# A change to a kernel

A Trainium2 kernel in raw Bass. Each change is traced through the code before it is run; then its result is given, and at the end why.

## The inputs

The reference program's inputs, by name, type and shape:

~~~text
x: float32 [16, 128, 144]
cond_1152: float32 [16, 144]
L0_cond_w_qkv: float32 [144, 432]
L0_cond_b_qkv: float32 [432]
L0_cond_w_proj: float32 [144, 144]
L0_cond_b_proj: float32 [144]
L0_cond_w_fc1: float32 [144, 576]
L0_cond_b_fc1: float32 [576]
L0_cond_w_fc2: float32 [576, 144]
L0_cond_b_fc2: float32 [144]
L0_cond_w_ada: float32 [144, 864]
L0_cond_b_ada: float32 [864]
~~~

## The kernel

This version passes the check below. Parts that the changes do not touch are left out, as marked.

~~~python
from contextlib import ExitStack
import numpy as np
import concourse.bass as bass
from concourse import mybir
F32 = mybir.dt.float32
BF16 = mybir.dt.bfloat16
ACT = mybir.ActivationFunctionType
ALU = mybir.AluOpType
AX = mybir.AxisListType
B, N, D, H = 16, 128, 144, 16
HD = D // H
HID = 4 * D
P = 128
EPS = 1e-6
SCALE = float(HD) ** -0.5
LEFT = D - P
PARTS = 3
SPLIT_ROWS = 6 * LEFT
LROWS = SPLIT_ROWS + PARTS
GB = 2
GT = GB * N
GROUPS = B // GB
QKC = 3
QKR = 2 * D // QKC
PROD_ROWS = PARTS * PARTS * HD
MAX_ROW = 96
SROWS = MAX_ROW + PARTS
QUADS = H // 4
VW = HD + 1
SLOTS = 4
HCH = [(0, 128), (128, 128), (256, 128), (384, 96), (480, 96)]
NCH = len(HCH)
WCOLS = 3 * D + D + HID
C_V, C_P, C_F = 2 * D, 3 * D, 4 * D
BF16_ONES = float(np.array([0x3F803F80], np.uint32).view(np.float32)[0])
SPARE = 128
def build(nc, x, cond, w_all, w_fc2, w_ada, masks, fill, out):
    ctx = ExitStack()
    with ctx:
        def sb(name, shape, dt=F32):
            return ctx.enter_context(nc.sbuf_tensor(name, shape, dt))
        def sem(name):
            return ctx.enter_context(nc.semaphore(name))
        bank = [ctx.enter_context(nc.psum_tensor(f"bank{i}", [P, 512], F32)) for i in range(8)]
        parts_d = nc.dram_tensor("parts_d", [B, PARTS + 2, HD, 2, H, N], BF16, kind="Internal").ap()
        left_d = nc.dram_tensor("left_d", [B, 4 * LEFT], F32, kind="Internal").ap()
        gate_d = nc.dram_tensor("gate_d", [B, 2 * D], F32, kind="Internal").ap()
# ... lines 48 to 91 left out
        qt = sb("qt", [P, SLOTS, H * N], BF16)
        kt = sb("kt", [P, SLOTS, H * N], BF16)
# ... lines 94 to 98 left out
        ex = sb("ex", [P, QUADS, 4 * N])
        ot = sb("ot", [P, QUADS * N])
        rd = sb("rd", [P, H])
        at = sb("at", [P, D])
# ... lines 103 to 110 left out
        passed = sem("passed")
        cond_in, wa_in, wm_in, wrest_in, wl_in, wl2_in, w2_in = (sem(n) for n in (
            "cond_in", "wa_in", "wm_in", "wrest_in", "wl_in", "wl2_in", "w2_in"))
        x_in = [sem(f"x_in{q}") for q in range(4)]
        consts, ident_zero, fill_in, set_by_dve = sem("consts"), sem("ident_zero"), sem("fill_in"), sem("set_by_dve")
        silu_exp, silu_step, silu_ready = sem("silu_exp"), sem("silu_step"), sem("silu_ready")
        ct_turned, ct_copied, ada_done, mod_ready = sem("ct_turned"), sem("ct_copied"), sem("ada_done"), sem("mod_ready")
        rows_ready, bl_in, gates_in = sem("rows_ready"), sem("bl_in"), sem("gates_in")
        left_out, gate_out = sem("left_out"), sem("gate_out")
        wl_step, wl_ready = sem("wl_step"), sem("wl_ready")
        stat_step, mv_ready, ve_ready, rs_ready = sem("stat_step"), sem("mv_ready"), sem("ve_ready"), sem("rs_ready")
        xn_ready = [sem("xn_ready0"), sem("xn_ready2")]
        left_step = [sem("left_step0"), sem("left_step2")]
        left_ready = [sem("left_ready0"), sem("left_ready2")]
        xt_done = [sem("xt_done0"), sem("xt_done2")]
        ht_ready = [sem("ht_ready0"), sem("ht_ready2")]
        hl_ready = [sem("hl_ready0"), sem("hl_ready2")]
        qk_done, hi_ready, rest_ready, mid_ready, lo_ready = (sem(n) for n in (
            "qk_done", "hi_ready", "rest_ready", "mid_ready", "lo_ready"))
        v_done, v_copied, ones_set = sem("v_done"), sem("v_copied"), sem("ones_set")
        parts_out = [sem(f"parts_out{p}") for p in range(2)]
        qk_in, v_in = ([sem(f"{n}{k}") for k in range(SLOTS)] for n in ("qk_in", "v_in"))
        max_in = sem("max_in")
        s_done, max_ready, nm_step, nm_ready = sem("s_done"), sem("max_ready"), sem("nm_step"), sem("nm_ready")
        nmt_done, nmt_copied = sem("nmt_done"), sem("nmt_copied")
        st_done, ex_ready, pv_done, ot_copied = sem("st_done"), sem("ex_ready"), sem("pv_done"), sem("ot_copied")
        on_done, rd_ready, at_ready = sem("on_done"), sem("rd_ready"), sem("at_ready")
        alt_step, alt_ready, att_done, att_copied = sem("alt_step"), sem("alt_ready"), sem("att_done"), sem("att_copied")
        proj_done, pr_ready, x1_ready = sem("proj_done"), sem("pr_ready"), sem("x1_ready")
        st2_done, mv2_ready, ve2_ready, rs2_ready = sem("st2_done"), sem("mv2_ready"), sem("ve2_ready"), sem("rs2_ready")
        f1_done, g_ready, f2_done, fr_ready, y_ready = (sem(n) for n in (
            "f1_done", "g_ready", "f2_done", "fr_ready", "y_ready"))
        y_out = [sem(f"y_out{p}") for p in range(2)]
        block = ctx.enter_context(nc.Block())
        x_tok = x.rearrange("b n d -> n b d")
        out_tok = out.rearrange("b n d -> n b d")
        def head(i, j):
            h = 4 * i + j
            return slice(h * N, (h + 1) * N)
        def units(engine, unit):
            unit(0, 0, 0)
            with engine.Fori(0, B // SLOTS - 1) as it:
                for k in range(SLOTS):
                    unit(SLOTS * it + 1 + k, 1 + k, it)
            for k in range(SLOTS - 1):
                unit(B - SLOTS + 1 + k, 1 + k, B // SLOTS - 1)
        def ahead(u, n):
            return not isinstance(u, int) or u + n < B
        @block.sync
        def _(sp):
            for s in (*parts_out, *y_out):
                sp.sem_inc(s, SPARE)
            sp.dma_start(cs[:, :], cond).then_inc(cond_in, 16)
            sp.dma_start(wa[:, :], w_ada[0:P, :]).then_inc(wa_in, 16)
            sp.dma_start(wal[:, :], w_ada[P:D + 1, :]).then_inc(wa_in, 16)
            def x_load(q):
                sp.dma_start(xs[:, 4 * q:4 * q + 4, :], x_tok[:, 4 * q:4 * q + 4, :]).then_inc(x_in[q], 16)
            def left_rows_load(lo, hi, sem_in):
                lrows, brow, n = w_all[P:D, lo:hi], w_all[D:D + 1, lo:hi], hi - lo
                sp.dma_start(wlf[0:SPLIT_ROWS, lo:hi], bass.AP(tensor=lrows.tensor, offset=lrows.offset,
                             ap=[[0, 6], [WCOLS, LEFT], [1, n]])).then_inc(sem_in, 16)
                sp.dma_start(wlf[SPLIT_ROWS:LROWS, lo:hi], bass.AP(tensor=brow.tensor, offset=brow.offset,
                             ap=[[0, PARTS], [1, n]])).then_inc(sem_in, 16)
            x_load(0)
            sp.dma_start(msk[:, :], masks).then_inc(wl_in, 16)
            left_rows_load(0, C_P, wl_in)
            sp.dma_start(wm[:, 0:C_P], w_all[0:P, 0:C_P]).then_inc(wm_in, 16)
            x_load(1)
            sp.wait_ge(rows_ready, 2)
# ... lines 180 to 182 left out
            sp.wait_ge(left_out, 16)
            sp.dma_start(bl[:, :, :], bass.AP(tensor=left_d.tensor, offset=left_d.offset,
                         ap=[[0, P], [1, B * 4 * LEFT]])).then_inc(bl_in, 16)
            for tile, rows in ((kt, SROWS - PROD_ROWS), (qt, MAX_ROW - PROD_ROWS)):
                sp.dma_start(tile[PROD_ROWS:PROD_ROWS + rows, :, :].bitcast(F32), bass.AP(tensor=fill.tensor,
                             offset=fill.offset, ap=[[H * N // 2, rows], [0, SLOTS], [1, H * N // 2]])).then_inc(fill_in, 16)
            sp.wait_ge(rows_ready, 3)
            sp.dma_start(gate_d, gate_r[:, :]).then_inc(gate_out, 16)
            left_rows_load(C_P, WCOLS, wl2_in)
            sp.dma_start(wm[:, C_P:WCOLS], w_all[0:P, C_P:WCOLS]).then_inc(wrest_in, 16)
            sp.wait_ge(gate_out, 16)
            sp.dma_start(gates[:, :, :], bass.AP(tensor=gate_d.tensor, offset=gate_d.offset,
                         ap=[[0, P], [1, B * 2 * D]])).then_inc(gates_in, 16)
            sp.dma_start(w2[:, 0:3, :], w_fc2[0:3 * P, :].rearrange("(c p) n -> p c n", p=P)).then_inc(w2_in, 16)
            sp.dma_start(w2[0:96, 3, :], w_fc2[HCH[3][0]:HCH[4][0], :]).then_inc(w2_in, 16)
            sp.dma_start(w2[0:97, 4, :], w_fc2[HCH[4][0]:HID + 1, :]).then_inc(w2_in, 16)
            def parts_store(g, p):
                sp.wait_ge(lo_ready, QKC * (g + 1) + SPARE)
                for b in range(GB):
                    dst = parts_d[bass.ds(g * GB + b, 1)].rearrange("o l (c e) a h t -> (e a h) (o l c) t", c=QKC)
                    src = qkp[:, p, :, :, b * N:(b + 1) * N].rearrange("p l c t -> p (l c) t")
                    sp.dma_start(dst[:, 0:PARTS * QKC], src).then_inc(parts_out[p], 16)
                    sp.dma_start(dst[:, PARTS * QKC:(PARTS + 2) * QKC], src[:, 0:2 * QKC]).then_inc(parts_out[p], 16)
            with sp.Fori(0, GROUPS // 2) as i:
                for p in range(2):
                    parts_store(2 * i + p, p)
            def qk_load(b, slot):
                k = parts_d[bass.ds(b, 1), 0:PARTS, :, 1].rearrange("o l d h t -> (o l d) (h t)")
                q = parts_d[bass.ds(b, 1), 0:PARTS, :, 0].rearrange("o l d h t -> (o l d) (h t)")
                row, block_of = 2 * H * N, HD * 2 * H * N
                for tile, a, rot in ((kt, k, 0), (qt, q, block_of)):
                    src = bass.AP(tensor=a.tensor, offset=a.offset, ap=[[row, PARTS * HD], [rot, PARTS], [1, H * N]])
                    sp.dma_start(tile[0:PROD_ROWS, slot, :], src).then_inc(qk_in[slot], 16)
            def v_load(b, slot):
                sp.dma_start(vt[:, slot], v_all[:, bass.ds(b, 1)].rearrange("p o h w -> p (o h) w")).then_inc(v_in[slot], 16)
            def max_load(b, slot):
                sp.wait_ge(nmt_copied, b + 1)
                sp.dma_start(qt[MAX_ROW:SROWS, slot, :], nmt[:, :]).then_inc(max_in, 16)
            for p in range(2):
                sp.wait_ge(parts_out[p], SPARE + 64 * GROUPS // 2)
            sp.wait_ge(fill_in, 32)
            for b in range(3):
                qk_load(b, b)
            sp.wait_ge(v_copied, SPARE + GROUPS)
            for b in range(2):
                v_load(b, b)
            max_load(0, 0)
            def attention_loads(u, k, it):
                if ahead(u, 3):
                    sp.wait_ge(st_done, 4 * u + SPARE)
                    sp.sem_inc(passed, 1)
                    qk_load(u + 3, (k + 3) % SLOTS)
                if ahead(u, 1):
                    max_load(u + 1, (k + 1) % SLOTS)
                if ahead(u, 2):
                    sp.wait_ge(pv_done, 4 * (u - 1) + SPARE)
                    sp.sem_inc(passed, 1)
                    v_load(u + 2, (k + 2) % SLOTS)
            units(sp, attention_loads)
            with sp.Fori(0, GROUPS // 2) as i:
                for p in range(2):
                    g = 2 * i + p
                    sp.wait_ge(y_ready, GB * (g + 1) + SPARE)
                    sp.dma_start(out_tok[:, bass.ds(g * GB, GB), :], yo[:, p]).then_inc(y_out[p], 16)
            for p in range(2):
                sp.wait_ge(y_out[p], SPARE + 16 * GROUPS // 2)
        @block.gpsimd
        def _(pool):
# ... lines 251 to 265 left out
            def rstd(q):
                c = slice(4 * q, 4 * q + 4)
                pool.wait_ge(mv_ready, 4 * q + 4)
                nc.gpsimd.tensor_scalar(ve[:, c], mv[:, c, 1], EPS, None, ALU.add).then_inc(ve_ready, 1)
                pool.wait_ge(ve_ready, q + 1)
                nc.gpsimd.tensor_tensor(rs[:, c], ve[:, c], mhalf[:, c], ALU.pow).then_inc(rs_ready, 1)
            rstd(0)
            rstd(1)
            def left_parts(ph, g, p):
# ... lines 275 to 277 left out
                L = lt[:, p, :, 0:SPLIT_ROWS].rearrange("p b (r w) -> p b r w", w=LEFT)
                a1 = L[:, :, 0]
                def times(v, r):
                    return v[:, :, None, :].to_broadcast([P, GB, r, LEFT])
# ... lines 282 to 298 left out
            def pool_phase0(g, p):
                pool.wait_ge(xt_done[0], g + 1)
                left_parts(0, g + 2, p)
# ... lines 302 to 317 left out
            def residual(n):
                pool.wait_ge(pr_ready, n + 1 + SPARE)
                nc.gpsimd.tensor_tensor(x1[:, bass.ds(n, 1)].rearrange("p o d -> p (o d)"), pr[:, :],
                                        xs[:, bass.ds(n, 1)].rearrange("p o d -> p (o d)"), ALU.add).then_inc(x1_ready, 1)
            def pool_attention(u, k, it):
                if isinstance(u, int) and u == 0:
                    return
                alt_parts(at[:, P:D], u - 1)
                residual(u - 1)
# ... lines 327 to 329 left out
            def rstd2(g, p):
                pool.wait_ge(mv2_ready, GB * (g + 1))
                nc.gpsimd.tensor_tensor(ve2[:, p], mv2[:, p, :, 1], epsilon[:, :], ALU.add).then_inc(ve2_ready, 1)
                pool.wait_ge(ve2_ready, g + 1)
                nc.gpsimd.tensor_tensor(rs2[:, p], ve2[:, p], mhalf[:, 0:GB], ALU.pow).then_inc(rs2_ready, 1)
            def residual2(it, p):
                g = 2 * it + p
                for b in range(GB):
                    pool.wait_ge(fr_ready, GB * g + b + 1 + SPARE)
                    pool.wait_ge(y_out[p], 16 * it + SPARE)
                    nc.gpsimd.tensor_tensor(yo[:, p, b], fr[:, p, b],
                                            x1[:, bass.ds(g * GB + b, 1)].rearrange("p o d -> p (o d)"),
                                            ALU.add).then_inc(y_ready, 1)
            for g in range(2):
                rstd2(g, g)
                left_parts(1, g, g)
            with pool.Fori(0, GROUPS // 2 - 1) as i:
                for p in range(2):
                    g = 2 * i + p
# ... lines 349 to 352 left out
            for p in range(2):
                residual2(GROUPS // 2 - 1, p)
        @block.scalar
        def _(act):
            for s in (v_copied, ex_ready, ot_copied, att_copied, g_ready):
                act.sem_inc(s, SPARE)
            act.wait_ge(cond_in, 16)
            nc.scalar.activation(ce[:, :], cs[:, :], ACT.Exp, scale=-1.0).then_inc(silu_exp, 1)
            act.wait_ge(ada_done, 2)
            for q in range(4):
                nc.scalar.activation(mod[:, q, :], bank[2][:, q * B:(q + 1) * B], ACT.Copy, bias=float(q % 2))\
                    .then_inc(mod_ready, 1)
            def modulate(ph, g, p):
                act.wait_ge(xt_done[ph], g + 1)
                for b in range(GB):
                    s = bass.ds(g * GB + b, 1)
                    ins = nc.scalar.activation(ht[:, p, b * N:(b + 1) * N], bank[0][:, b * N:(b + 1) * N], ACT.Identity,
                                               bias=mod[:, 2 * ph, s], scale=mod[:, 2 * ph + 1, s])
                    ins.then_inc(ht_ready[ph], 1)
            act.wait_ge(mod_ready, 4)
            modulate(0, 0, 0)
            def act_phase0(it, p, last):
                g = 2 * it + p
                if not last:
                    modulate(0, g + 1, 1 - p)
                act.wait_ge(parts_out[p], 64 * it + SPARE)
                for c in range(QKC):
                    act.wait_ge(qk_done, QKC * g + c + 1)
                    nc.scalar.activation(qkp[:, p, 0, c, :], bank[2 + c][0:QKR, 0:GT], ACT.Copy).then_inc(hi_ready, 1)
                act.wait_ge(v_done, g + 1)
                nc.scalar.activation(v_all[:, bass.ds(g * GB, GB), :, 0:HD].rearrange("p b h d -> p (b h) d"),
                                     bank[5][:, 0:GB * D].rearrange("p (k d) -> p k d", d=HD),
                                     ACT.Copy).then_inc(v_copied, 1)
                for c in range(QKC):
                    act.wait_ge(rest_ready, QKC * g + c + 1 + SPARE)
                    nc.scalar.activation(qkp[:, p, 1, c, :], qkr[:, p, c, :], ACT.Copy).then_inc(mid_ready, 1)
            with act.Fori(0, GROUPS // 2 - 1) as i:
                for p in range(2):
                    act_phase0(i, p, False)
            act_phase0(GROUPS // 2 - 1, 0, False)
            act_phase0(GROUPS // 2 - 1, 1, True)
            def nmt_copy(b):
                act.wait_ge(nmt_done, b + 1)
                nc.scalar.activation(nmt[:, :], bank[6][0:PARTS * H, 2 * N:2 * N + N // 2].bitcast(BF16), ACT.Copy)\
                    .then_inc(nmt_copied, 1)
            nmt_copy(0)
            def att_copy(n):
                act.wait_ge(att_done, 2 * n + 1 + SPARE)
                act.wait_ge(proj_done, n + SPARE)
                nc.scalar.activation(att[:, :], bank[6][:, 0:N], ACT.Copy).then_inc(att_copied, 1)
                act.wait_ge(att_done, 2 * (n + 1) + SPARE)
                nc.scalar.activation(atl[:, :], bank[7][0:LROWS, 2 * N:2 * N + N // 2].bitcast(BF16), ACT.Copy)\
                    .then_inc(att_copied, 1)
            def act_attention(u, k, it):
                for i in range(QUADS):
                    act.wait_ge(st_done, QUADS * u + i + 1 + SPARE)
                    act.wait_ge(pv_done, QUADS * (u - 1) + i + 1 + SPARE)
                    nc.scalar.activation(ex[:, i, :], bank[2 + i % 2][:, :], ACT.Exp, scale=SCALE).then_inc(ex_ready, 1)
                    if i == 1 and ahead(u, 1):
                        act.wait_ge(max_in, 16 * (u + 1))
                        nmt_copy(u + 1)
                if not (isinstance(u, int) and u == 0):
                    att_copy(u - 1)
                act.wait_ge(pv_done, QUADS * (u + 1) + SPARE)
                act.wait_ge(on_done, u + SPARE)
                nc.scalar.activation(ot[:, :], bank[4][:, :], ACT.Copy).then_inc(ot_copied, 1)
            units(act, act_attention)
            att_copy(B - 1)
            modulate(1, 0, 0)
            def act_mlp(g, p, last):
                for c, (_, m) in enumerate(HCH):
                    act.wait_ge(f1_done, NCH * g + c + 1)
                    act.wait_ge(f2_done, GB * (g - 1) + SPARE)
                    nc.scalar.activation(hg[0:m, p, c, :], bank[2 + c % 4][0:m, 0:GT], ACT.Gelu_apprx_tanh)\
                        .then_inc(g_ready, 1)
                    if c == 2 and not last:
                        modulate(1, g + 1, 1 - p)
# ... lines 430 to 435 left out
        def _(dve):
# ... lines 437 to 450 left out
            def statistics(q):
                dve.wait_ge(x_in[q], 16)
                for b in range(4 * q, 4 * q + 4):
                    nc.vector.bn_stats(st[:, b, :], xs[:, b, :]).then_inc(stat_step, 1)
                for b in range(4 * q, 4 * q + 4):
                    dve.wait_ge(stat_step, b + 1)
                    nc.vector.bn_aggr(mv[:, b, :], st[:, b, :]).then_inc(mv_ready, 1)
# ... lines 458 to 463 left out
            statistics(1)
            def weight_parts(n, lo, hi):
                c = slice(lo, hi)
                nc.vector.tensor_copy(wlb[:, c], wlf[:, c]).then_inc(wl_step, 1)
                dve.wait_ge(wl_step, 3 * n + 1)
                nc.vector.scalar_tensor_tensor(out=wlr[:, c], in0=wlb[:, c], scalar=msk[:, 0:1], in1=wlf[:, c],
                                               op0=ALU.mult, op1=ALU.add).then_inc(wl_step, 1)
                dve.wait_ge(wl_step, 3 * n + 2)
                nc.vector.tensor_copy(wlb[:, c], wlr[:, c]).then_inc(wl_step, 1)
                dve.wait_ge(wl_step, 3 * n + 3)
                nc.vector.scalar_tensor_tensor(out=wl[:, c], in0=wlb[:, c], scalar=msk[:, 1:2], in1=wlr[:, c],
                                               op0=ALU.mult, op1=ALU.add).then_inc(wl_ready, 1)
            def normalise(ph, g, p):
                for b in range(GB):
                    s = bass.ds(g * GB + b, 1)
                    src = (xs, x1)[ph][:, s].rearrange("p o d -> p (o d)")
                    mean = mv[:, s, 0] if ph == 0 else mv2[:, p, b, 0:1]
                    rstd = rs[:, s] if ph == 0 else rs2[:, p, b:b + 1]
                    ins = nc.vector.tensor_scalar(xn[:, p, b, :], src, mean, rstd, ALU.subtract, ALU.mult)
                ins.then_inc(xn_ready[ph], 1)
            def left_copy(ph, g, p):
                dve.wait_ge(xt_done[ph], g + 1)
                nc.vector.tensor_copy(hl[:, p, :], bank[1][0:LROWS, 0:GT // 2].bitcast(BF16)).then_inc(hl_ready[ph], 1)
# ... lines 487 to 489 left out
            dve.wait_ge(wl_in, 48)
            weight_parts(0, 0, C_P)
            dve.wait_ge(ada_done, 3)
            nc.vector.tensor_copy(gate_r[:, :], bank[7][0:B, 0:2 * D]).then_inc(rows_ready, 1)
# ... lines 494 to 497 left out
            def dve_phase0(g, p, more, last):
                if more:
                    dve.wait_ge(xt_done[0], g + 1)
                    normalise(0, g + 2, p)
                if not last:
                    left_copy(0, g + 1, 1 - p)
                dve.wait_ge(lo_ready, QKC * (g - 1) + SPARE)
                for c in range(QKC):
                    dve.wait_ge(hi_ready, QKC * g + c + 1)
                    nc.vector.tensor_tensor(qkr[:, p, c, :], bank[2 + c][0:QKR, 0:GT], qkp[:, p, 0, c, :],
                                            ALU.subtract).then_inc(rest_ready, 1)
                for c in range(QKC):
                    dve.wait_ge(mid_ready, QKC * g + c + 1)
                    nc.vector.tensor_tensor(qkp[:, p, 2, c, :], qkr[:, p, c, :], qkp[:, p, 1, c, :],
                                            ALU.subtract).then_inc(lo_ready, 1)
            with dve.Fori(0, GROUPS // 2 - 1) as i:
                for p in range(2):
                    dve_phase0(2 * i + p, p, True, False)
            dve_phase0(GROUPS - 2, 0, False, False)
            dve_phase0(GROUPS - 1, 1, False, True)
            dve.wait_ge(wl2_in, 32)
            weight_parts(1, C_P, WCOLS)
            def negated_max(b, q, i):
                dve.wait_ge(s_done, QUADS * b + i + 1)
                nc.vector.tensor_reduce(nm[:, q, 4 * i:4 * i + 4], bank[i % 2][:, :].rearrange("p (h m) -> p h m", h=4),
                                        AX.X, ALU.max, negate=True).then_inc(max_ready, 1)
            def max_parts(b, q):
                dve.wait_ge(max_ready, QUADS * (b + 1))
                dve.wait_ge(nmt_done, b)
                nc.vector.tensor_copy(nmp[:, 0, :], nm[:, q, :]).then_inc(nm_step, 1)
                dve.wait_ge(nm_step, 3 * b + 1)
                nc.vector.tensor_tensor(nmr[:, :], nm[:, q, :], nmp[:, 0, :], ALU.subtract).then_inc(nm_step, 1)
                nc.vector.tensor_tensor(nmp[:, 1, :], nm[:, q, :], nmp[:, 0, :], ALU.subtract).then_inc(nm_step, 1)
                dve.wait_ge(nm_step, 3 * b + 3)
                nc.vector.tensor_tensor(nmp[:, 2, :], nmr[:, :], nmp[:, 1, :], ALU.subtract).then_inc(nm_ready, 1)
            for i in range(QUADS):
                negated_max(0, 0, i)
            max_parts(0, 0)
            for i in range(QUADS):
                negated_max(1, 1, i)
            max_parts(1, 1)
            heads = bank[5][:, :].rearrange("p (h w) -> p h w", h=H)
            def dve_denominators(n):
                dve.wait_ge(on_done, n + 1 + SPARE)
                nc.vector.reciprocal(rd[:, :], heads[:, :, HD]).then_inc(rd_ready, 1)
            def dve_divide(n):
                dve.wait_ge(rd_ready, n + 1)
                dve.wait_ge(att_done, 2 * n + SPARE)
                nc.vector.tensor_tensor(at[:, :].rearrange("p (h d) -> p h d", h=H), heads[:, :, 0:HD],
                                        rd[:, :, None].to_broadcast([P, H, HD]), ALU.mult).then_inc(at_ready, 1)
            def gate(n):
                dve.wait_ge(proj_done, n + 1 + SPARE)
                dve.wait_ge(x1_ready, n + SPARE)
                nc.vector.tensor_tensor(pr[:, :], bank[7][:, 0:D], gates[:, bass.ds(n, 1), 0:D].rearrange("p o d -> p (o d)"),
                                        ALU.mult).then_inc(pr_ready, 1)
            dve.wait_ge(gates_in, 16)
            def dve_attention(u, k, it):
                tail = not (isinstance(u, int) and u == 0)
                if tail:
                    dve_denominators(u - 1)
                    dve_divide(u - 1)
                if ahead(u, 2):
                    for i in range(QUADS):
                        negated_max(u + 2, k % 2, i)
                    max_parts(u + 2, k % 2)
                if tail:
                    gate(u - 1)
            units(dve, dve_attention)
            dve_denominators(B - 1)
            dve_divide(B - 1)
            gate(B - 1)
            def statistics2(g, p):
                for b in range(GB):
                    dve.wait_ge(x1_ready, GB * g + b + 1 + SPARE)
                    nc.vector.bn_stats(st2[:, p, b, :], x1[:, bass.ds(g * GB + b, 1)].rearrange("p o d -> p (o d)"))\
                        .then_inc(st2_done, 1)
                dve.wait_ge(st2_done, GB * (g + 1))
                dve.sem_inc(passed, 1)
                for b in range(GB):
                    nc.vector.bn_aggr(mv2[:, p, b, :], st2[:, p, b, :]).then_inc(mv2_ready, 1)
            def gate2(g, p):
                for b in range(GB):
                    dve.wait_ge(f2_done, GB * g + b + 1 + SPARE)
                    dve.wait_ge(y_ready, GB * (g - 1) + SPARE)
                    nc.vector.tensor_tensor(fr[:, p, b, :], bank[6 + b][:, 0:D],
                                            gates[:, bass.ds(g * GB + b, 1), D:2 * D].rearrange("p o d -> p (o d)"),
                                            ALU.mult).then_inc(fr_ready, 1)
            for g in range(2):
# ... lines 586 to 589 left out
            left_copy(1, 0, 0)
            def dve_mlp(g, p, more, last):
                if more:
                    statistics2(g + 2, p)
                    dve.wait_ge(rs2_ready, g + 3)
                    dve.wait_ge(xt_done[1], g + 1)
                    normalise(1, g + 2, p)
                if not last:
                    left_copy(1, g + 1, 1 - p)
                gate2(g, p)
# ... lines 600 to 605 left out
        def _(pe):
# ... lines 607 to 614 left out
            last_dims = (wa[:, :].rearrange("p (q d) -> p q d", d=D), wal[:, :].rearrange("p (q d) -> p q d", d=D))
            nc.tensor.matmul(bank[6][0:B, 0:6 * LEFT], ct[:, :], last_dims[0][:, :, P:D], start=True, stop=False)
            nc.tensor.matmul(bank[6][0:B, 0:6 * LEFT], ctl[:, :], last_dims[1][:, :, P:D], start=False, stop=True)\
                .then_inc(ada_done, 1)
            for n, q in enumerate((0, 1, 3, 4)):
                dst = bank[2][:, n * B:(n + 1) * B]
                nc.tensor.matmul(dst, wa[:, q * D:q * D + P], ct[:, :], start=True, stop=False)
                mm = nc.tensor.matmul(dst, wal[:, q * D:q * D + P], ctl[:, :], start=False, stop=True)
            mm.then_inc(ada_done, 1)
            nc.tensor.matmul(bank[7][0:B, 0:2 * D], ct[:, :], last_dims[0][:, 2:6:3, :], start=True, stop=False)
            nc.tensor.matmul(bank[7][0:B, 0:2 * D], ctl[:, :], last_dims[1][:, 2:6:3, :], start=False, stop=True)\
                .then_inc(ada_done, 1)
            def turn(ph, g, p):
                pe.wait_ge(xn_ready[ph], g + 1)
                for b in range(GB):
                    nc.tensor.transpose(bank[0][:, b * N:(b + 1) * N], xn[:, p, b, 0:P], ident[:, :])
                pe.wait_ge(left_ready[ph], 2 * (g + 1))
                parts = bank[1][0:LROWS, 0:GT // 2].bitcast(BF16)
                for b in range(GB):
                    mm = nc.tensor.transpose(parts[:, b * N:(b + 1) * N], lt[:, p, b, :], ident_b[:, :])
                mm.then_inc(xt_done[ph], 1)
            pe.wait_ge(ones_set, 6)
            turn(0, 0, 0)
            pe.wait_ge(wm_in, 16)
            pe.wait_ge(wl_ready, 1)
            pe.wait_ge(mod_ready, 4)
            def pe_phase0(g, p, last):
                if not last:
                    pe.wait_ge(ht_ready[0], GB * (g + 1))
                    pe.wait_ge(hl_ready[0], g + 1)
                    turn(0, g + 1, 1 - p)
                else:
                    pe.wait_ge(ht_ready[0], GB * (g + 1))
                    pe.wait_ge(hl_ready[0], g + 1)
                for c in range(QKC):
                    pe.wait_ge(rest_ready, QKC * (g - 1) + c + 1 + SPARE)
                    w = slice(c * QKR, (c + 1) * QKR)
                    dst = bank[2 + c][0:QKR, 0:GT]
                    nc.tensor.matmul(dst, wm[:, w], ht[:, p, :], start=True, stop=False)
                    nc.tensor.matmul(dst, wl[:, w], hl[:, p, :], start=False, stop=True).then_inc(qk_done, 1)
                pe.wait_ge(v_copied, g + SPARE)
                for b in range(GB):
                    dst, t = bank[5][:, b * D:(b + 1) * D], slice(b * N, (b + 1) * N)
                    nc.tensor.matmul(dst, ht[:, p, t], wm[:, C_V:C_P], start=True, stop=False)
                    mm = nc.tensor.matmul(dst, hl[:, p, t], wl[:, C_V:C_P], start=False, stop=True)
                mm.then_inc(v_done, 1)
            with pe.Fori(0, GROUPS // 2 - 1) as i:
                for p in range(2):
                    pe_phase0(2 * i + p, p, False)
            pe_phase0(GROUPS - 2, 0, False)
            pe_phase0(GROUPS - 1, 1, True)
            def scores_q(b, slot, i):
                for j in range(4):
                    mm = nc.tensor.matmul(bank[i % 2][:, j * N:(j + 1) * N], qt[0:MAX_ROW, slot, head(i, j)],
                                          kt[0:MAX_ROW, slot, head(i, j)], start=True, stop=True)
                mm.then_inc(s_done, 1)
            def scores_k(slot, i):
                for j in range(4):
                    mm = nc.tensor.matmul(bank[2 + i % 2][:, j * N:(j + 1) * N], kt[0:SROWS, slot, head(i, j)],
                                          qt[0:SROWS, slot, head(i, j)], start=True, stop=True)
                mm.then_inc(st_done, 1)
            def values(slot, i):
                for j in range(4):
                    mm = nc.tensor.matmul(bank[4][32 * j:32 * j + VW, i * N:(i + 1) * N], vt[:, slot, 4 * i + j, :],
                                          ex[:, i, j * N:(j + 1) * N], start=True, stop=True)
                mm.then_inc(pv_done, 1)
            def turn_max():
                pe.sem_inc(passed, 1)
                nc.tensor.transpose(bank[6][0:PARTS * H, 2 * N:2 * N + N // 2].bitcast(BF16),
                                    nmp[:, :, :].rearrange("p l h -> p (l h)"), ident_b[:, :]).then_inc(nmt_done, 1)
            pe.wait_ge(fill_in, 32)
            pe.wait_ge(set_by_dve, 2)
            pe.wait_ge(rows_ready, 3)
            for b in range(2):
                pe.wait_ge(qk_in[b], 32)
                for i in range(QUADS):
                    if b + i // 2 > 0:
                        pe.wait_ge(max_ready, QUADS * b + i - 1)
                    scores_q(b, b, i)
                if b == 0:
                    pe.wait_ge(nm_ready, 1)
                    turn_max()
            pe.wait_ge(rest_ready, QKC * GROUPS + SPARE)
            pe.wait_ge(v_copied, GROUPS + SPARE)
            def turn_result(n):
                pe.wait_ge(ot_copied, n + 1 + SPARE)
                pe.wait_ge(at_ready, n + SPARE)
                for i in range(QUADS):
                    mm = nc.tensor.transpose(bank[5][:, i * N:(i + 1) * N], ot[:, i * N:(i + 1) * N], ident[:, :])
                mm.then_inc(on_done, 1)
            def turn_back(n):
                pe.wait_ge(at_ready, n + 1 + SPARE)
                nc.tensor.transpose(bank[6][:, 0:N], at[:, 0:P], ident[:, :]).then_inc(att_done, 1)
            def turn_back_parts(n):
                pe.wait_ge(alt_ready, 2 * (n + 1))
                pe.wait_ge(pr_ready, n + SPARE)
                nc.tensor.transpose(bank[7][0:LROWS, 2 * N:2 * N + N // 2].bitcast(BF16), alt[:, :], ident_b[:, :])\
                    .then_inc(att_done, 1)
            def project(n):
                pe.wait_ge(att_copied, 2 * (n + 1) + SPARE)
                nc.tensor.matmul(bank[7][:, 0:D], att[:, :], wm[:, C_P:C_F], start=True, stop=False)
                nc.tensor.matmul(bank[7][:, 0:D], atl[:, :], wl[:, C_P:C_F], start=False, stop=True).then_inc(proj_done, 1)
            def pe_attention(u, k, it):
                tail = not (isinstance(u, int) and u == 0)
                k2 = (k + 2) % SLOTS
                def keys(i):
                    pe.wait_ge(ex_ready, QUADS * u + i - 1 + SPARE)
                    scores_k(k % SLOTS, i)
                def pv(i):
                    pe.wait_ge(ex_ready, QUADS * u + i + 1 + SPARE)
                    values(k % SLOTS, i)
                def queries(i):
                    if ahead(u, 2):
                        pe.wait_ge(max_ready, QUADS * (u + 2) + i - 1)
                        scores_q(u + 2, k2, i)
                pe.wait_ge(max_in, 16 * (u + 1))
# ... lines 731 to 738 left out
                if ahead(u, 2):
                    pe.wait_ge(qk_in[k2], 32 * (it + 1 + (k + 2) // SLOTS))
                queries(0)
                pe.wait_ge(v_in[k % SLOTS], 16 * (it + 1 + k // SLOTS))
                pe.wait_ge(ot_copied, u + SPARE)
                pv(0)
# ... lines 745 to 760 left out
            pe.wait_ge(wrest_in, 16)
            pe.wait_ge(wl_ready, 2)
            units(pe, pe_attention)
            turn_result(B - 1)
            turn_back(B - 1)
            turn_back_parts(B - 1)
            project(B - 1)
            turn(1, 0, 0)
            pe.wait_ge(w2_in, 48)
            pe.wait_ge(pr_ready, B + SPARE)
            def pe_mlp(g, p, last):
                def hidden(c):
                    before = NCH * g if c == 0 else NCH * g + 1 if c == 4 else NCH * (g - 1) + c + 1
                    pe.wait_ge(g_ready, before + SPARE)
                    h0, m = HCH[c]
                    w = slice(C_F + h0, C_F + h0 + m)
                    dst = bank[2 + c % 4][0:m, 0:GT]
                    nc.tensor.matmul(dst, wm[:, w], ht[:, p, :], start=True, stop=False)
                    nc.tensor.matmul(dst, wl[:, w], hl[:, p, :], start=False, stop=True).then_inc(f1_done, 1)
                pe.wait_ge(ht_ready[1], GB * (g + 1))
                pe.wait_ge(hl_ready[1], g + 1)
                for c in range(3):
                    hidden(c)
                if not last:
                    turn(1, g + 1, 1 - p)
                hidden(3)
                hidden(4)
                for b in range(GB):
                    pe.wait_ge(fr_ready, GB * (g - 1) + b + 1 + SPARE)
                    for c, (_, m) in enumerate(HCH):
                        rows = m + (c == NCH - 1)
                        if b == 0:
                            pe.wait_ge(g_ready, NCH * g + c + 1 + SPARE)
                        mm = nc.tensor.matmul(bank[6 + b][:, 0:D], hg[0:rows, p, c, b * N:(b + 1) * N],
                                              w2[0:rows, c, :], start=(c == 0), stop=(c == NCH - 1))
                    mm.then_inc(f2_done, 1)
            with pe.Fori(0, GROUPS // 2 - 1) as i:
                for p in range(2):
                    pe_mlp(2 * i + p, p, False)
            pe_mlp(GROUPS - 2, 0, False)
            pe_mlp(GROUPS - 1, 1, True)
def part_masks():
    part = np.array([n for m in range(PARTS) for n in range(PARTS - m) for _ in range(LEFT)] + list(range(PARTS)))
    return np.stack([-(part > 0).astype(np.float32), -(part > 1).astype(np.float32)], axis=1)
def below_products():
    rows = np.zeros((SROWS - PROD_ROWS, H * N // 2), np.float32)
    rows[MAX_ROW - PROD_ROWS:] = BF16_ONES
    return rows
def kernel(x, cond_1152, L0_cond_w_qkv, L0_cond_b_qkv, L0_cond_w_proj, L0_cond_b_proj, L0_cond_w_fc1,
# ... lines 810 to 812 left out
    def with_bias(w, b):
        return np.concatenate([np.asarray(w), np.asarray(b)[None]], axis=0)
# ... lines 815 to 828 left out
    args = [nc.dram_tensor(k, a.shape, mybir.dt.from_np(a.dtype), kind="ExternalInput").ap() for k, a in arrays.items()]
    args.append(nc.dram_tensor("out_x", (B, N, D), F32, kind="ExternalOutput").ap())
# ... lines 831 to 834 left out
~~~

## The check

Each version is built for the chip and then run in the instruction-level simulator with its race detector on. The run must end, and the outputs must be finite and agree with the reference within bounds. A version can fail by a data race, a semaphore race, a deadlock, NaN or inf, wrong values, a read of memory that it has not written, or a refusal by the build. The simulator fills memory that was never written with NaN and refuses most reads of bytes that still belong to an earlier tile.

## Change 1, to the kernel above

~~~diff
--- before.py
+++ after.py
@@ -129,6 +129,7 @@
             "qk_done", "hi_ready", "rest_ready", "mid_ready", "lo_ready"))
         v_done, v_copied, ones_set = sem("v_done"), sem("v_copied"), sem("ones_set")
         parts_out = [sem(f"parts_out{p}") for p in range(2)]
+        again_out = [sem(f"again_out{p}") for p in range(2)]
         qk_in, v_in = ([sem(f"{n}{k}") for k in range(SLOTS)] for n in ("qk_in", "v_in"))
         max_in = sem("max_in")
         s_done, max_ready, nm_step, nm_ready = sem("s_done"), sem("max_ready"), sem("nm_step"), sem("nm_ready")
@@ -199,13 +200,15 @@
             def parts_store(g, p):
                 sp.wait_ge(lo_ready, QKC * (g + 1) + SPARE)
                 for b in range(GB):
-                    dst = parts_d[bass.ds(g * GB + b, 1)].rearrange("o l (c e) a h t -> (e a h) (o l c) t", c=QKC)
+                    dst = parts_d[bass.ds(g * GB + b, 1), 0:PARTS].rearrange("o l (c e) a h t -> (e a h) (o l c) t", c=QKC)
                     src = qkp[:, p, :, :, b * N:(b + 1) * N].rearrange("p l c t -> p (l c) t")
-                    sp.dma_start(dst[:, 0:PARTS * QKC], src).then_inc(parts_out[p], 16)
-                    sp.dma_start(dst[:, PARTS * QKC:(PARTS + 2) * QKC], src[:, 0:2 * QKC]).then_inc(parts_out[p], 16)
-            with sp.Fori(0, GROUPS // 2) as i:
-                for p in range(2):
-                    parts_store(2 * i + p, p)
+                    sp.dma_start(dst, src).then_inc(parts_out[p], 16)
+            def again(g, p, n):
+                sp.wait_ge(parts_out[p], SPARE + 16 * GB * (n + 1))
+                q = parts_d[bass.ds(g * GB, GB), :, :, 0]
+                first = q[:, 0:2].rearrange("b l d h t -> (l d) b (h t)")
+                behind = q[:, PARTS:PARTS + 2].rearrange("b l d h t -> (l d) b (h t)")
+                sp.dma_start(behind, first).then_inc(again_out[p], 16)
             def qk_load(b, slot):
                 k = parts_d[bass.ds(b, 1), 0:PARTS, :, 1].rearrange("o l d h t -> (o l d) (h t)")
                 q = parts_d[bass.ds(b, 1), 0:PARTS, :, 0].rearrange("o l d h t -> (o l d) (h t)")
@@ -218,14 +221,26 @@
             def max_load(b, slot):
                 sp.wait_ge(nmt_copied, b + 1)
                 sp.dma_start(qt[MAX_ROW:SROWS, slot, :], nmt[:, :]).then_inc(max_in, 16)
-            for p in range(2):
-                sp.wait_ge(parts_out[p], SPARE + 64 * GROUPS // 2)
+            parts_store(0, 0)
+            with sp.Fori(0, 2) as i:
+                for k in range(2):
+                    parts_store(2 * i + 1 + k, (1 + k) % 2)
+                    again(2 * i + k, k, i)
+            parts_store(5, 1)
+            again(4, 0, 2)
             sp.wait_ge(fill_in, 32)
-            for b in range(3):
+            for b in range(2):
+                sp.wait_ge(again_out[0], 16)
                 qk_load(b, b)
-            sp.wait_ge(v_copied, SPARE + GROUPS)
+            parts_store(6, 0)
+            again(5, 1, 2)
+            sp.wait_ge(again_out[1], 16)
+            qk_load(2, 2)
+            sp.wait_ge(v_copied, SPARE + 1)
             for b in range(2):
                 v_load(b, b)
+            parts_store(7, 1)
+            again(6, 0, 3)
             max_load(0, 0)
             def attention_loads(u, k, it):
                 if ahead(u, 3):
@@ -238,6 +253,11 @@
                     sp.wait_ge(pv_done, 4 * (u - 1) + SPARE)
                     sp.sem_inc(passed, 1)
                     v_load(u + 2, (k + 2) % SLOTS)
+                if isinstance(u, int) and u == 0:
+                    again(GROUPS - 1, 1, GROUPS // 2 - 1)
+                    for p in range(2):
+                        sp.wait_ge(again_out[p], 16 * GROUPS // 2)
+                    sp.wait_ge(v_copied, SPARE + GROUPS)
             units(sp, attention_loads)
             with sp.Fori(0, GROUPS // 2) as i:
                 for p in range(2):
@@ -375,7 +395,7 @@
                 g = 2 * it + p
                 if not last:
                     modulate(0, g + 1, 1 - p)
-                act.wait_ge(parts_out[p], 64 * it + SPARE)
+                act.wait_ge(parts_out[p], 16 * GB * it + SPARE)
                 for c in range(QKC):
                     act.wait_ge(qk_done, QKC * g + c + 1)
                     nc.scalar.activation(qkp[:, p, 0, c, :], bank[2 + c][0:QKR, 0:GT], ACT.Copy).then_inc(hi_ready, 1)
@@ -506,6 +526,9 @@
                     dve.wait_ge(hi_ready, QKC * g + c + 1)
                     nc.vector.tensor_tensor(qkr[:, p, c, :], bank[2 + c][0:QKR, 0:GT], qkp[:, p, 0, c, :],
                                             ALU.subtract).then_inc(rest_ready, 1)
+                if last:
+                    negated_max(0, 0, 0)
+                    negated_max(0, 0, 1)
                 for c in range(QKC):
                     dve.wait_ge(mid_ready, QKC * g + c + 1)
                     nc.vector.tensor_tensor(qkp[:, p, 2, c, :], qkr[:, p, c, :], qkp[:, p, 1, c, :],
@@ -514,13 +537,13 @@
                 for p in range(2):
                     dve_phase0(2 * i + p, p, True, False)
             dve_phase0(GROUPS - 2, 0, False, False)
-            dve_phase0(GROUPS - 1, 1, False, True)
-            dve.wait_ge(wl2_in, 32)
-            weight_parts(1, C_P, WCOLS)
             def negated_max(b, q, i):
                 dve.wait_ge(s_done, QUADS * b + i + 1)
                 nc.vector.tensor_reduce(nm[:, q, 4 * i:4 * i + 4], bank[i % 2][:, :].rearrange("p (h m) -> p h m", h=4),
                                         AX.X, ALU.max, negate=True).then_inc(max_ready, 1)
+            dve_phase0(GROUPS - 1, 1, False, True)
+            negated_max(0, 0, 2)
+            negated_max(0, 0, 3)
             def max_parts(b, q):
                 dve.wait_ge(max_ready, QUADS * (b + 1))
                 dve.wait_ge(nmt_done, b)
@@ -530,12 +553,12 @@
                 nc.vector.tensor_tensor(nmp[:, 1, :], nm[:, q, :], nmp[:, 0, :], ALU.subtract).then_inc(nm_step, 1)
                 dve.wait_ge(nm_step, 3 * b + 3)
                 nc.vector.tensor_tensor(nmp[:, 2, :], nmr[:, :], nmp[:, 1, :], ALU.subtract).then_inc(nm_ready, 1)
-            for i in range(QUADS):
-                negated_max(0, 0, i)
             max_parts(0, 0)
             for i in range(QUADS):
                 negated_max(1, 1, i)
             max_parts(1, 1)
+            dve.wait_ge(wl2_in, 32)
+            weight_parts(1, C_P, C_F)
             heads = bank[5][:, :].rearrange("p (h w) -> p h w", h=H)
             def dve_denominators(n):
                 dve.wait_ge(on_done, n + 1 + SPARE)
@@ -562,6 +585,8 @@
                     max_parts(u + 2, k % 2)
                 if tail:
                     gate(u - 1)
+                if isinstance(u, int) and u == B - 2:
+                    weight_parts(2, C_F, WCOLS)
             units(dve, dve_attention)
             dve_denominators(B - 1)
             dve_divide(B - 1)
@@ -638,6 +663,11 @@
             pe.wait_ge(wm_in, 16)
             pe.wait_ge(wl_ready, 1)
             pe.wait_ge(mod_ready, 4)
+            def scores_q(b, slot, i):
+                for j in range(4):
+                    mm = nc.tensor.matmul(bank[i % 2][:, j * N:(j + 1) * N], qt[0:MAX_ROW, slot, head(i, j)],
+                                          kt[0:MAX_ROW, slot, head(i, j)], start=True, stop=True)
+                mm.then_inc(s_done, 1)
             def pe_phase0(g, p, last):
                 if not last:
                     pe.wait_ge(ht_ready[0], GB * (g + 1))
@@ -652,6 +682,10 @@
                     dst = bank[2 + c][0:QKR, 0:GT]
                     nc.tensor.matmul(dst, wm[:, w], ht[:, p, :], start=True, stop=False)
                     nc.tensor.matmul(dst, wl[:, w], hl[:, p, :], start=False, stop=True).then_inc(qk_done, 1)
+                    if last and c < 2:
+                        pe.wait_ge(fill_in, 32)
+                        pe.wait_ge(qk_in[0], 32)
+                        scores_q(0, 0, c)
                 pe.wait_ge(v_copied, g + SPARE)
                 for b in range(GB):
                     dst, t = bank[5][:, b * D:(b + 1) * D], slice(b * N, (b + 1) * N)
@@ -663,11 +697,6 @@
                     pe_phase0(2 * i + p, p, False)
             pe_phase0(GROUPS - 2, 0, False)
             pe_phase0(GROUPS - 1, 1, True)
-            def scores_q(b, slot, i):
-                for j in range(4):
-                    mm = nc.tensor.matmul(bank[i % 2][:, j * N:(j + 1) * N], qt[0:MAX_ROW, slot, head(i, j)],
-                                          kt[0:MAX_ROW, slot, head(i, j)], start=True, stop=True)
-                mm.then_inc(s_done, 1)
             def scores_k(slot, i):
                 for j in range(4):
                     mm = nc.tensor.matmul(bank[2 + i % 2][:, j * N:(j + 1) * N], kt[0:SROWS, slot, head(i, j)],
@@ -682,14 +711,12 @@
                 pe.sem_inc(passed, 1)
                 nc.tensor.transpose(bank[6][0:PARTS * H, 2 * N:2 * N + N // 2].bitcast(BF16),
                                     nmp[:, :, :].rearrange("p l h -> p (l h)"), ident_b[:, :]).then_inc(nmt_done, 1)
-            pe.wait_ge(fill_in, 32)
             pe.wait_ge(set_by_dve, 2)
             pe.wait_ge(rows_ready, 3)
             for b in range(2):
                 pe.wait_ge(qk_in[b], 32)
-                for i in range(QUADS):
-                    if b + i // 2 > 0:
-                        pe.wait_ge(max_ready, QUADS * b + i - 1)
+                for i in range(2 - 2 * b, QUADS):
+                    pe.wait_ge(max_ready, QUADS * b + i - 1)
                     scores_q(b, b, i)
                 if b == 0:
                     pe.wait_ge(nm_ready, 1)
@@ -767,6 +794,7 @@
             project(B - 1)
             turn(1, 0, 0)
             pe.wait_ge(w2_in, 48)
+            pe.wait_ge(wl_ready, 3)
             pe.wait_ge(pr_ready, B + SPARE)
             def pe_mlp(g, p, last):
                 def hidden(c):
~~~

### Trace

1. Hunks in order.
 - New semaphores `again_out0` and `again_out1`.
 - `parts_store` issues one DMA per image (parts 0..2 of `parts_d`) instead of two. `again` copies q parts 0,1 to parts 3,4, DRAM to DRAM, on `again_out[p]`.
 - SP's store loop is unrolled and interleaved with `again`, `qk_load` and `v_load`. The waits on `parts_out` at 64*4 and on `v_copied` at GROUPS before the loads go.
 - Unit 0 issues the last `again` and takes the full waits.
 - ACT's `parts_out` threshold becomes 32*it+SPARE.
 - DVE: `negated_max(0,0,0..3)` moves around the last phase-0 group. `weight_parts` is split into n=1 and n=2.
 - PE: `scores_q` moves up, and two calls go inside the last phase-0 group. The `fill_in` wait moves, the priming loop starts at i=2 for b=0, and there is a new wait `wl_ready` 3.

2. Store and copy shapes. HD=9 and QKC=3, so e=3 and (e a h)=3*2*16=96=QKR. `(o l c)` gives 9 entries, matching `src` with l=3, c=3. In `again`, l 0..1 by d 0..8 merges to 18 rows because the l stride is 9 times the d stride, over 2 images and 2048 elements; source and target agree. Both sides are DRAM, bf16 to bf16, issued from SP. Legal.

3. `parts_out` counts. Per group GB=2 DMAs of 16 give 32. `again(0,0,0)` waits SPARE+32, `again(2,0,1)` SPARE+64, `again(6,0,3)` SPARE+128. Is the next store of the same parity already in flight at such a wait? The order is store 0; store 1, again 0; store 2, again 1; store 3, again 2; store 4, again 3; store 5, again 4; store 6, again 5; store 7, again 6; and in unit 0 again 7. Each `again(g)` precedes store g+2, so each threshold is the full count then possible. ACT's `16 * GB * it + SPARE` for group g=2it+p is the total of the earlier stores; store g itself follows ACT's writes through `lo_ready`. Consistent.

4. `again_out[0]` counts. Before `sp.wait_ge(again_out[0], 16)` SP has issued again 0, again 2 and again 4, each `.then_inc(again_out[p], 16)`, 48 in all. Is there any wait on `again_out[0]` between again 0 and again 2? The lines between are `parts_store(2,0)` (waits `lo_ready` 9+SPARE), `again(1,1,0)` (waits `parts_out[1]`), `parts_store(3,1)` (waits `lo_ready`), then again 2's own wait on `parts_out[0]`. None of them waits on `again_out[0]`. Nor does ACT, DVE or PE wait on `again_out`. So no wait on `again_out[0]` stands between the three copies, and 16 is one third of the total.

5. Does sharing SP's queue order them? The Trainium skill's DMA page says completion is not FIFO per issuing engine, and that when two DMAs in flight share one semaphore, a lower threshold can be met partly by the later one's engine completions before the earlier has landed. This wait has that shape: again 2 and again 4 share `again_out[0]` with again 0, and 16 is less than their total.

6. Does the load need that copy? `qk_load` for q uses `ap=[[row, 27], [rot, 3], ...]` with rot one part, so it reads parts 0..4, and parts 3,4 come only from `again`. Images 0 and 1 are group 0, so these loads read what again 0 wrote. The parity-1 twin is the same: again 1, 3 and 5 are issued before `sp.wait_ge(again_out[1], 16)`, and `qk_load(2,2)` then reads group 1, as does `qk_load(3,...)` in unit 0. The last waits, 64 on each, are full totals and sound for image 4 onward.

7. Other DMA semaphores. `wl_in` 48, `wl2_in` 32, `w2_in` 48 and `fill_in` 32 are waited at their full totals. `x_in` is split by quarter of the images, `qk_in` and `v_in` by slot. `max_in` is chained by `nmt_copy`'s wait before the next load. `again_out` at 16 differs from all of these.

8. Deadlock around the early scores. PE at group 7, c=0, waits `qk_in[0]` 32. SP reaches `qk_load(0)` after store 5 (`lo_ready` 18) and again 4, both independent of group 7. DVE in group 7 does its three `qkr` subtractions; PE's c=2 matmul needs no `max_ready`. Then `negated_max(0,0,0)` needs `s_done` 1 and the next needs 2, which PE gives. Then `lo_ready` reaches 24 and store 7 proceeds. No cycle.

9. Banks. `scores_q(0,0,0)` overwrites bank 0 after PE's `ht_ready[0]` 16, and bank 1 after `hl_ready[0]` 8: ACT and DVE are finished there. For b=0, i=2 waits `max_ready` 1 and i=3 waits 2; b=1 waits 3..6. Each bank is read before reuse.

10. V. `v_load(0)` and `v_load(1)` need group 0, for which `v_copied` SPARE+1 suffices. `v_load(2)` in unit 0 follows `max_load(0)` and `max_load(1)`, whose `nmt_copied` waits come after all of ACT's phase-0 copies in ACT's FIFO. Ordered.

11. Weights. `weight_parts(1, C_P, C_F)` increments `wl_step` 4..6 and `wl_ready` to 2; n=2 waits 7..9 and gives `wl_ready` 3, at u=14, which `units` passes as an int (13, 14, 15). PE waits 3 before `pe_mlp`. Column ranges are disjoint. `set_by_dve` is now waited after the first scores; its setter is in unseen lines. The operands `qt` and `kt` rows 0..95 come from `qk_in` and `fill_in`, both waited.

12. Weighing. Names, shapes, banks and progress close. The fault is `sp.wait_ge(again_out[0], 16)` with three DMAs incrementing that semaphore and no wait on it between them, repeated for `again_out[1]`. The values would probably come out right in a timed run, since again 0 is issued long before. The wait is met before the dependent DRAM read, so a semaphore race is expected to be reported ahead of any data race on `parts_d`. The forecast is C; the remaining doubt is whether the detector takes DMAs of one queue as ordered.

Verdict before the run: it fails with a semaphore race (chance of passing: 19 in 100).

### Result

The version failed with a semaphore race.

~~~text
SemaphoreRace: SP (I-170) waits for semaphore $156 again_out0 >= 16, which can be met by SP (I-133) (incremented it to 16) and also by SP (I-167) (incremented it to 48): on hardware the wait may pass after either.
~~~

## Trying a fix

Step 4 found this fault: the message's I-133 increment to 16 and I-167 increment to 48 match the first and third of three copies on `again_out0`. The wait needs their total, 48; the `again_out[1]` wait in step 6 needs 48 too.

~~~diff
--- before.py
+++ after.py
@@ -231,9 +231,9 @@
             sp.wait_ge(fill_in, 32)
             for b in range(2):
-                sp.wait_ge(again_out[0], 16)
+                sp.wait_ge(again_out[0], 48)
                 qk_load(b, b)
             parts_store(6, 0)
             again(5, 1, 2)
-            sp.wait_ge(again_out[1], 16)
+            sp.wait_ge(again_out[1], 48)
             qk_load(2, 2)
             sp.wait_ge(v_copied, SPARE + 1)
~~~

Groups 0, 2, 4 and then 1, 3, 5 each give exactly 48 before the patched waits. Groups 6 and 7 are copied only after the waits, so no uncounted increment can meet them. The copies awaited depend on groups up to 6, not on the early scores in group 7, so no cycle arises. The remaining risk is a fault that the first one hid, in the moved scores or a left-out line. Chance of passing: 86 in 100.

The patched version passed the check.

Both waits now count all the copies issued on their semaphore before them, and the check passes; the patched version was not run on a chip. The patch cures the fault and keeps the early loads. It gives up the overlap of images 0 and 1's q and k loads with the copy of group 4, and of image 2's with that of group 5. A semaphore per copy would keep that overlap.

## Why change 1 failed

For a wait for at least a count, an uncounted increment is safe when ordered after the wait or after the counted increments; in the check's ordering the later copies were neither. Before the change, parts 3 and 4 came from stores counted on `parts_out`, awaited at their full total.

The run does not show what a chip would do. By the Trainium skill's DMA page, HWDGE writes 16 − k at once, so if the 18 rows set k to 9, three copies post 21 that stand for no landed data. The same page has each DMA's increment land only after the earlier writes of its engine, and SP waits for all of stores 2 and 4 before it issues `again(4, 0, 2)`. Whether a stale read could follow on a chip was not run.

The trace in hindsight. Step 4 decided the case and holds: three copies issued, no intervening wait on `again_out`, and 16 against a possible 48. Step 5 gave the right rule. The result settles step 12's doubt for the semaphore: the checker does not take the increments of these DMAs from one issuing engine as ordered. The twin at `sp.wait_ge(again_out[1], 16)`, named in step 6, is not in the message; the patched version raises it to 48 as well, and no run tested it alone. Step 12's remark that values would probably come out right is a guess, not run. Step 11 left the setter of `set_by_dve` to lines left out.

To carry over. Where several DMAs share a completion semaphore, list for each wait the increments that it does not count. Each of them must be ordered after the wait or after the increments that it counts; otherwise wait for the total issued so far, or give the DMAs separate semaphores. Here the wait on `parts_out`, for the input of the next copy, did not give that order in the check.
